# A change to a kernel

A Trainium2 kernel in raw Bass. Each change is traced through the code before it is run; then its result is given, and at the end why.

## The inputs

From the reference program:

~~~python
kernel_name = 'mk_metaformer_d2_conv_nhwc256_r2_0e1d6f'
~~~

The reference program's inputs, by name, type and shape:

~~~text
x: float32 [4, 32, 32, 128]
L0_conv_v_w: float32 [128, 256]
L0_conv_v_b: float32 [256]
L0_conv_qd_w: float32 [128, 144]
L0_conv_qd_b: float32 [144]
L0_conv_qs_w: float32 [128, 72]
L0_conv_qw_w: float32 [128, 72]
L0_conv_qw_b: float32 [72]
L0_conv_out_w: float32 [256, 128]
L0_conv_out_b: float32 [128]
L0_conv_prior: float32 [1, 1, 1, 1, 9, 2]
L0_conv_dscale: float32 [1, 1, 1, 8, 1, 1]
L0_ffn_gate_w: float32 [128, 8]
L0_ffn_gate_b: float32 [8]
L0_ffn_w1: float32 [8, 128, 512]
L0_ffn_b1: float32 [8, 512]
L0_ffn_w2: float32 [8, 512, 128]
L0_ffn_b2: float32 [8, 128]
L1_conv_Wqkv: float32 [128, 384]
L1_conv_bqkv: float32 [384]
L1_conv_rpb: float32 [8, 13, 13]
L1_conv_Wproj: float32 [128, 128]
L1_conv_bproj: float32 [128]
L1_ffn_gate_w: float32 [128, 8]
L1_ffn_gate_b: float32 [8]
L1_ffn_w1: float32 [8, 128, 512]
L1_ffn_b1: float32 [8, 512]
L1_ffn_w2: float32 [8, 512, 128]
L1_ffn_b2: float32 [8, 128]
~~~

## The kernel

This version passes the check below. Parts that the changes do not touch are left out, as marked.

~~~python
from contextlib import ExitStack
import numpy as np
import concourse.bass as bass
from concourse import mybir
ALU = mybir.AluOpType
ACT = mybir.ActivationFunctionType
AX = mybir.AxisListType
F32 = mybir.dt.float32
I32 = mybir.dt.int32
U32 = mybir.dt.uint32
P = 128
B, H, W, D = 4, 32, 32, 128
TILE_ROWS = P // W
TB = H // TILE_ROWS
NT = B * TB
G, C, K = 8, 32, 9
GK = G * K
CORNERS = 4
DG = G - 1
NQ = DG
QJ = K
PATCH = CORNERS * C
PADM = W + 1
PATCHES = H * W + PADM
MAX_SCALE = 6.0
CORNER_AT = [0, 1, W, W + 1]
VW, OFFW = G * C, GK * 4
E, F = 8, 512
FC = F // P
CAPACITY = -(-5 * B * H * W // (4 * E))
BIGGEST = float(np.finfo(np.float32).max)
NH, HD, WIN = 8, 16, 7
BLK = 4
NB = W // BLK
KW = BLK + WIN - 1
KK = KW * KW
HALO = WIN // 2
PH = H + 2 * HALO
RING = 1
QRING = 4
LEAD = TB + 1
PLEAD = 2
SRING = 4
MADE = 3
PLACES = ("norm", "turn", "offsets", "places", "corners")
class Steps:
    def __init__(self, sem, names):
        self.sem, self.names, self.at = sem, names.split(), 0
    def begin(self, eng, begun=0):
        eng.sem_inc(self.sem, (2 + begun) * len(self.names))
# ... lines 51 to 54 left out
    def done(self, name, turn):
        return self.sem, turn * len(self.names) + (2 * len(self.names) + self.names.index(name) + 1)
    def all(self, turn):
        return self.done(self.names[-1], turn)
class Landed:
    def __init__(self, sem, dmas=1, ahead=1):
        self.sem, self.dmas, self.ahead = sem, dmas, ahead
    def begin(self, eng, begun=0):
        eng.sem_inc(self.sem, 16 * self.dmas * (self.ahead + begun))
    def one(self):
        return self.sem, 16
    def through(self, turn):
        return self.sem, turn * (16 * self.dmas) + (1 + self.ahead) * 16 * self.dmas
def build(nc, x, v_w, v_b, qd_w, qd_b, qs_w, qw_w, qw_b, out_w, out_b, prior, dscale,
# ... lines 69 to 71 left out
    with ctx:
        def sb(name, shape, dt=F32):
            return ctx.enter_context(nc.sbuf_tensor(name, shape, dt))
        def sem(name):
            return ctx.enter_context(nc.semaphore(name))
        def bank(name):
            return ctx.enter_context(nc.psum_tensor(name, [P, 512], F32))
        patches = nc.dram_tensor("patches", (B * G * PATCHES, PATCH), F32, kind="Internal").ap()
        vpad = nc.dram_tensor("vpad", (B * PH, PH, D), F32, kind="Internal").ap()
        X = sb("X", [P, NT, D])
# ... lines 82 to 95 left out
        rows = sb("rows", [1, 2, D])
        w1 = [sb(f"w1_{n}", [D, E, F]) for n in range(2)]
        w2 = [sb(f"w2_{n}", [P, E * FC, D]) for n in range(2)]
        b1 = [sb(f"b1_{n}", [P, E * FC]) for n in range(2)]
# ... lines 100 to 107 left out
        bias = sb("bias", [P, 3, 3, KK])
        rank = sb("rank", [P, SRING, GK], U32)
        wq = sb("wq", [P, SRING, GK * CORNERS])
        spot = sb("spot", [P, SRING, 3, K])
        st_p, mv_p = sb("st_p", [P, NT, 6]), sb("mv_p", [P, NT, 2])
        rs_p = sb("rs_p", [P, NT])
        got = sb("got", [P, NQ, QJ * PATCH])
# ... lines 115 to 119 left out
        summed_T = sb("summed_T", [P, 2, P])
        st_m, mv_m, sd_m, rs_m = sb("st_m", [P, 6]), sb("mv_m", [P, 2]), sb("sd_m", [P, 2]), sb("rs_m", [P, 1])
        st_q, mv_q, sd_q, rs_q = sb("st_q", [P, 6]), sb("mv_q", [P, 2]), sb("sd_q", [P, 2]), sb("rs_q", [P, 1])
        xn_q, xt_q = sb("xn_q", [P, D]), sb("xt_q", [D, P])
        xn_m = [sb(f"xn_m{n}", [P, D]) for n in range(2)]
        xt_m = [sb(f"xt_m{n}", [D, P]) for n in range(2)]
        route_b = [sb(f"route{n}", [P, 7, E]) for n in range(2)]
        small = [sb(f"small{n}", [P, 6]) for n in range(2)]
        gate_T = [sb(f"gate_T{n}", [E, P]) for n in range(2)]
        share = [sb(f"share{n}", [P, D]) for n in range(2)]
        hid = sb("hid", [P, 2, FC, P])
        acc = sb("acc", [P, D])
        fin = sb("fin", [P, 3, D])
        QT = sb("QT", [P, QRING, NB, BLK * BLK])
        KT = sb("KT", [P, RING * PH, PH])
        vt = sb("vt", [P, D])
        soft = sb("soft", [P, 4, NB])
        turns = sb("turns", [P, 1024])
        qbd = turns[:, :].rearrange("p (j h q) -> p j h q", j=NB, h=NH)
        spread = turns[:, :].rearrange("p (c q) -> p c q", c=TB)
        PT = sb("PT", [P, NB, P])[:, :, :]
        OT = sb("OT", [P, NH, P])[:, :, :]
        OT_of = OT.rearrange("p h (a k w) -> p (h a) k w", a=BLK, k=2)
        vwin = sb("vwin", [P, NB, D])[:, :, :]
        prob = sb("prob", [P, NB, KK])[:, :, :]
        arena = sb("arena", [P, 4 * D + VW + OFFW + 17 * GK])
        cut = [0]
        def part(n):
            cut[0] += n
            return arena[:, cut[0] - n:cut[0]]
        xn_p, xt_p = part(D), part(P)
        xn_o, xt_o = part(D), part(P)
        vsb, osb = part(VW), part(OFFW)
        sg = part(GK)
        pp, fl, fr, fr0, tmp = (part(2 * GK) for _ in range(5))
        wlin = part(4 * GK)
        wyw = part(2 * GK)
        pint = wyw.bitcast(I32)
        first_xn = got[:, 3, :].rearrange("p (t d) -> p t d", t=LEAD)
        first_xt = got[:, 4, :].rearrange("p (t d) -> p t d", t=LEAD)
        first_vs = got[:, 1:3, :].rearrange("p q f -> p (q f)").rearrange("p (t f) -> p t f", f=VW)
        zeros = got[:, 0, 0:PATCHES]
        Z = [bank("Z0"), bank("Z1")]
        Y = [bank("Y0"), bank("Y1")]
        M = bank("M")
        N = [bank("N0"), bank("N1")]
        CV = bank("CV")
        RB = [CV, M]
        ALL = [*Z, *Y, M, *N, CV]
        x_in = [sem(f"x_in{part}") for part in range(2)]
        first_in = sem("first_in")
        place_in = sem("place_in")
        first_out = sem("first_out")
        const_in = sem("const_in")
        rpb_in = sem("rpb_in")
        edges_out = sem("edges_out")
        zeros_out = sem("zeros_out")
        zeros_set = sem("zeros_set")
        values_out = Landed(sem("values_out"), CORNERS)
        v_out = Landed(sem("v_out"), TILE_ROWS)
        v_in = Landed(sem("v_in"), KW)
        y_out = Landed(sem("y_out"))
        got_q = [Landed(sem(f"got_{q}"), QJ, ahead=0) for q in range(NQ)]
        setup = sem("setup")
        val_v = Steps(sem("val_v"), "xn vals dense")
        val_s = Steps(sem("val_s"), "xT")
        val_t = Steps(sem("val_t"), "xT vals")
        place_v = Steps(sem("place_v"), "xn offs e1 sig off pos clamp spot spotw int flt "
                        "above floor frac frac0 a0 in0 w0 a1 in1 w1 wy wq flc lin rank")
        place_s = Steps(sem("place_s"), "xT exp")
        place_t = Steps(sem("place_t"), "xT offs")
        dense_v = Steps(sem("dense_v"), "apart weigh m0 m1 m2 m3 m4 m5 m6 m7 m8")
        dense_s = Steps(sem("dense_s"), "abs tent s0 s1 out")
        dense_t = Steps(sem("dense_t"), "k0 k1 k2 k3 k4 k5 k6 k7 k8 look")
        ts = range(LEAD)
        first_v = Steps(sem("first_v"), " ".join([f"xn{t}" for t in ts] + [f"vals{t} dense{t}" for t in ts]))
        first_s = Steps(sem("first_s"), " ".join(f"xT{t}" for t in ts))
        first_t = Steps(sem("first_t"), " ".join([f"xT{t}" for t in ts] + [f"vals{t}" for t in ts]))
        measured = sem("measured")
        gath_g = Steps(sem("gath_g"), "c0 c1")
        conv_v = Steps(sem("conv_v"), " ".join(f"m{q} r{q}" for q in range(NQ)) + " add")
        conv_t = Steps(sem("conv_t"), "T proj")
        conv_s = Steps(sem("conv_s"), "T")
        route_v = [Steps(sem(f"route{n}_v"), "stats aggr eps rstd xn lg max neg eqd first hot rsum pos taken "
                         "kept gate") for n in range(2)]
        route_s = [Steps(sem(f"route{n}_s"), "std xT exp gT b2") for n in range(2)]
        route_t = [Steps(sem(f"route{n}_t"), "xT lg cum gT b2") for n in range(2)]
        exp_v = Steps(sem("exp_v"), "a0 a1 a2 a3 a4 a5 a6 a7 fin clip fpart hi sign x1 x2")
        exp_s = Steps(sem("exp_s"), "h0 h1 h2 h3 h4 h5 h6 h7")
        exp_t = Steps(sem("exp_t"), "z0 z1 y0 z2 y1 z3 y2 z4 y3 z5 y4 z6 y5 z7 y6 y7")
        qkv_v = Steps(sem("qkv_v"), "stats aggr eps rstd xn q k v")
        qkv_s = Steps(sem("qkv_s"), "std xT")
        qkv_t = Steps(sem("qkv_t"), "xT qkv")
        att_v = Steps(sem("att_v"), "qbd s0 s1 max neg rsum norm o1 add")
        att_s = Steps(sem("att_s"), "exp p0 p1 o0")
        att_t = Steps(sem("att_t"), "s0 s1 p0 p1 o proj")
        passed = sem("passed")
        block = ctx.enter_context(nc.Block())
        def slots(eng, conv, route, experts, close, qkv, attend, values, places, dense):
            def slot(i, u1, u0, u0_before, ends, qk, att, e1, val=True, place=True, final=False):
                last = NT - 1
                placed = place if not isinstance(i, int) else 0 < i <= NT - PLEAD
                tents = not final
                def beside_second(e):
                    if e == 0:
                        if qk:
                            close(u0_before, 0, i - 2)
                        if e1:
                            route("gate", 1, i - 4)
                        if ends:
                            conv("turn", i - 1, i - 1 + PLEAD if placed else last)
                    if e == 1:
                        if ends:
                            conv("project", i - 1)
                            route("stats", 0, i - 1)
                        if e1:
                            route("gate_T", 1, i - 4)
                        dense("make", i, range(0, 2))
                    if e == 2:
                        if qk:
                            qkv("stats", i - 2, u0_before)
                        if ends:
                            route("norm", 0, i - 1)
                        if e1:
                            route("share", 1, i - 4)
                        dense("sum", i, range(0, 2), i - 4 if att else None)
                        dense("make", i, range(2, 4))
                    if e == 3:
                        if ends:
                            route("turn", 0, i - 1, u0_before)
                        if qk:
                            qkv("norm", i - 2)
                        dense("sum", i, range(2, 4))
                        dense("make", i, range(4, 5))
                        if placed:
                            places("places", i - 1 + PLEAD)
                    if e == 4:
                        if ends:
                            route("logits", 0, i - 1, u0_before)
                        if qk:
                            qkv("turn", i - 2)
                        if placed:
                            places("corners", i - 1 + PLEAD)
                        if val:
                            values("norm", i + LEAD)
                        if place:
                            places("norm", i + PLEAD)
                        dense("sum", i, range(4, 5))
                        dense("make", i, range(5, 7))
                    if e == 5:
                        if ends:
                            route("gate", 0, i - 1)
                        if qk:
                            qkv("project", i - 2)
                        dense("sum", i, range(5, 7))
                        dense("make", i, range(7, 9))
                    if e == 6:
                        if ends:
                            route("gate_T", 0, i - 1)
                        conv(0, i)
                        dense("sum", i, range(7, 9))
                        dense("copy", i)
                    if e == 7:
                        if ends:
                            route("share", 0, i - 1)
                        conv(1, i)
                        dense("look", i)
                def beside_first(e):
                    if e == 0:
                        if e1:
                            close(u1, 1, i - 4)
                        if att:
                            attend("queries", i - 3, i - 2, i)
                        if val:
                            values("turn", i + LEAD, i - 1 if ends else None)
                        conv(2, i)
                    if e == 1:
                        if att:
                            attend("scores", i - 3)
                        if val:
                            values("values", i + LEAD)
                        conv(3, i)
                    if e == 2:
                        if att:
                            attend("weights", i - 3)
                        if place:
                            places("turn", i + PLEAD, (i + LEAD if val else last, i - 1))
                        conv(4, i)
                    if e == 3:
                        if att:
                            attend("turn", i - 3)
                        if place:
                            places("offsets", i + PLEAD)
                        conv(5, i)
                    if e == 4:
                        if att:
                            attend("values", i - 3)
                        if final:
                            conv(6, i)
                    if e == 5:
                        if att:
# ... lines 321 to 452 left out
                    route("logits", 1, last, u + 3)
            def beside_4(e):
                if e == 0:
                    close(u + 3, 1, last - 1)
                    route("gate", 1, last)
                if e == 1:
                    route("gate_T", 1, last)
                if e == 2:
                    route("share", 1, last)
            experts(u, 0, last, beside_0)
            experts(u + 1, 1, last - 3, beside_1)
            experts(u + 2, 1, last - 2, beside_2)
            experts(u + 3, 1, last - 1, beside_3)
            experts(u + 4, 1, last, beside_4)
            close(u + 4, 1, last)
        CONSTS = PLACE_CONSTS = 0
        @block.sync
        def _(sp):
            nonlocal CONSTS, PLACE_CONSTS
            values_out.begin(sp, begun=LEAD)
            for landed in (v_out, v_in, y_out):
                landed.begin(sp)
            xv = x.rearrange("b h w d -> (b h w) d").rearrange("(t p) d -> p t d", p=P)
            sp.dma_start(X[:, 0:LEAD, :], xv[:, 0:LEAD, :]).then_inc(x_in[0], 16)
            first = [(ident[:, :], c_ident), (wv[:, :], v_w), (vb[:, :], v_b.partition_broadcast(P))]
            for dst, src in first:
                sp.dma_start(dst, src, allow_slow_non_contiguous=True).then_inc(first_in, 16)
            place_loads = [
                (ob[:, 0:2 * GK], qd_b.partition_broadcast(P)),
                (ob[:, 3 * GK:], qw_b.partition_broadcast(P)),
                (sg[:, 0:G], dscale.rearrange("a b c g e f -> (a b c g e f)").partition_broadcast(P)),
                (pr[:, :], prior.rearrange("a b c e k t -> (a b c e k t)").partition_broadcast(P)),
                (wo[:, 0:2 * GK], qd_w), (wo[:, 2 * GK:3 * GK], qs_w), (wo[:, 3 * GK:], qw_w),
                (pos[:, :, :], c_pos), (base[:, :, :], c_base), (iota[:, :], c_iota),
            ]
            for dst, src in place_loads:
                sp.dma_start(dst, src, allow_slow_non_contiguous=True).then_inc(place_in, 16)
            PLACE_CONSTS = 16 * len(place_loads)
            sp.wait_ge(zeros_set, 1)
            pv = patches.rearrange("(n m) f -> n m f", m=PATCHES)
            for q, at in enumerate(CORNER_AT):
                for m0, m1 in ((0, PADM - at), (PATCHES - at, PATCHES)):
                    if m1 > m0:
                        sp.dma_start(pv[:, m0:m1, q * C:(q + 1) * C],
                                     zeros[0:B * G, 0:(m1 - m0) * C].rearrange("n (m c) -> n m c", c=C))\
                            .then_inc(edges_out, 16)
            for t in range(LEAD):
                sp.wait_ge(*first_v.done(f"vals{t}", 0))
                n0, m0 = t // TB * G, (t % TB) * P
                for q, at in enumerate(CORNER_AT):
                    dst = pv[n0:n0 + G, m0 + PADM - at:m0 + PADM - at + P, q * C:(q + 1) * C]
                    sp.dma_start(dst.rearrange("g m c -> m g c"),
                                 first_vs[:, t, :].rearrange("p (g c) -> p g c", g=G)).then_inc(first_out, 16)
            sp.dma_start(X[:, LEAD:NT, :], xv[:, LEAD:NT, :]).then_inc(x_in[1], 16)
            loads = [
                (heads[:, :], c_heads), (dec[:, :], c_dec), (tri[:, :], c_tri),
                (ow[:, :, :], out_w.rearrange("(n p) d -> p n d", p=P)),
                (rows[:, 0, :], out_b.unsqueeze(0)), (rows[:, 1, :], bproj.unsqueeze(0)),
                (wqkv[:, :], Wqkv), (wp[:, 0, :], Wproj),
                (bq[:, :], bqkv[0:2 * D].rearrange("(n p) -> p n", p=P)),
                (bv[:, :], bqkv[2 * D:3 * D].partition_broadcast(P)),
                (bias[:, :, :, :], c_mask),
            ]
            for n, (gate_w, gate_b, m1, mb1, m2, mb2) in enumerate(moe_weights):
                loads += [
                    (gw[n][:, :], gate_w), (gb[n][:, :], gate_b.partition_broadcast(P)),
                    (w1[n][:, :, :], m1.rearrange("e d f -> d e f")),
                    (b1[n][:, :], mb1.rearrange("e (c p) -> p (e c)", p=P)),
                    (w2[n][:, :, :], m2.rearrange("e (c p) d -> p (e c) d", p=P)),
                    (b2[n][:, :], mb2),
                ]
            for dst, src in loads:
                sp.dma_start(dst, src, allow_slow_non_contiguous=True).then_inc(const_in, 16)
            CONSTS = 16 * len(loads)
            for qi in range(BLK):
                for qj in range(BLK):
                    q = qi * BLK + qj
                    sp.dma_start(prob[q:P:BLK * BLK, 0, :].rearrange("h (a c) -> h a c", a=KW),
                                 rpb[:, HALO - qi:HALO - qi + KW, HALO - qj:HALO - qj + KW])\
                        .then_inc(rpb_in, 16)
            sp.wait_ge(setup, 3)
            halo_zeros = KT[:, :, :].rearrange("p a w -> p (a w)")
            halo = HALO * PH * D // (B * G)
            for b in range(B):
                for r0 in (b * PH, (b + 1) * PH - HALO):
                    sp.dma_start(vpad[r0:r0 + HALO, :, :].rearrange("r w d -> (r w d)")
                                 .rearrange("(p f) -> p f", f=halo), halo_zeros[0:B * G, 0:halo]).then_inc(zeros_out, 16)
                for w0 in (0, PH - HALO):
                    sp.dma_start(vpad[b * PH + HALO:b * PH + HALO + H, w0:w0 + HALO, :]
                                 .rearrange("r w d -> r (w d)"), halo_zeros[0:H, 0:HALO * D]).then_inc(zeros_out, 16)
            def store_values(t):
                sp.wait_ge(*val_v.done("vals", t))
                b, m0 = t // TB, (t % TB) * P
                for q, at in enumerate(CORNER_AT):
                    dst = pv[bass.ds(b * G, G), bass.ds(m0 + (PADM - at), P), q * C:(q + 1) * C]
                    sp.dma_start(dst.rearrange("g m c -> m g c"),
                                 vsb.rearrange("p (g c) -> p g c", g=G)).then_inc(*values_out.one())
            def store_v(t):
                sp.wait_ge(*qkv_v.done("v", t))
                r = (t // TB) * PH + (t % TB) * TILE_ROWS + HALO
                for a in range(TILE_ROWS):
                    sp.dma_start(vpad[bass.ds(r + a, 1), HALO:HALO + W, :].rearrange("o w d -> (o w) d"),
                                 vt[a * W:(a + 1) * W, :]).then_inc(*v_out.one())
            windows = bass.AP(tensor=vpad.tensor, offset=0, ap=[
                [PH * D, B * PH], [D, KW], [BLK * D, NB], [1, D]])
            def load_window(t, stored):
                sp.wait_ge(*v_out.through(stored))
                sp.wait_ge(*att_t.done("o", t - 1))
                r = (t // TB) * PH + (t % TB) * TILE_ROWS
                for a in range(KW):
                    sp.dma_start(vwin[a * KW:(a + 1) * KW, :, :],
                                 windows[bass.ds(r + a, 1), :, :, :].rearrange("o c j d -> (o c) j d"))\
                        .then_inc(*v_in.one())
            yv = out.rearrange("b h w d -> (b h w) d")
            def store_out(t, u):
                sp.wait_ge(*exp_v.all(u))
                sp.dma_start(yv[bass.ds(t * P, P), :], X[:, bass.ds(t, 1), :].rearrange("p o d -> p (o d)"))\
                    .then_inc(*y_out.one())
            def slot(i, u1, qk, att, e1, val=True):
                if qk:
                    store_v(i - 2)
                if att:
                    load_window(i - 3, i - 2 if not isinstance(i, int) or i - 2 < NT else NT - 1)
                if e1:
                    store_out(i - 4, u1)
                if val:
                    store_values(i + LEAD)
            for i in range(4):
                slot(i, None, i > 1, i > 2, False)
            with sp.Fori(4, NT - LEAD) as i:
                slot(i, i * 2 - 5, True, True, True)
            with sp.Fori(NT - LEAD, NT) as i:
                slot(i, i * 2 - 5, True, True, True, val=False)
            u = 2 * NT - 5
            store_v(NT - 2)
            load_window(NT - 3, NT - 2)
            store_v(NT - 1)
            load_window(NT - 2, NT - 1)
            store_out(NT - 4, u + 1)
            load_window(NT - 1, NT - 1)
            for k in range(3):
                store_out(NT - 3 + k, u + 2 + k)
            sp.wait_ge(*y_out.through(NT - 1))
        @block.gpsimd
        def _(pool):
            gath_g.begin(pool)
            pool.memset(zeros, 0.0).then_inc(zeros_set, 1)
            pool.wait_ge(edges_out, 16 * 6)
            pool.wait_ge(first_out, 16 * CORNERS * LEAD)
            parts = (range(0, NQ - 2), range(NQ - 2, NQ))
            for b in range(B):
                if b > 0:
                    pool.wait_ge(*values_out.through(b * TB + TB - 1))
                table = patches[0:(b + 1) * G * PATCHES, :]
                with pool.Fori(b * TB, (b + 1) * TB) as t:
                    pool.wait_ge(*place_v.done("rank", t))
                    for k, groups in enumerate(parts):
                        if k == 1:
                            pool.wait_ge(*conv_v.done(f"r{NQ - 1}", t - 1))
                        j0, j1 = groups[0] * QJ, (groups[-1] + 1) * QJ
                        rt = rank[:, bass.ds(t % SRING, 1), j0:j1].rearrange("p o j -> p (o j)")
                        pool.tensor_copy(ranks[:, groups[0]:groups[-1] + 1, :].rearrange("p q j -> p (q j)"), rt)\
                            .then_inc(*gath_g.step(f"c{k}"))
                        pool.wait_ge(*gath_g.done(f"c{k}", t))
                        for q in groups:
                            pool.wait_ge(*conv_v.done(f"r{q}", t - 1))
                            pool.sem_inc(passed, 1)
                            for j in range(QJ):
                                pool.indirect_dma_start(
                                    out=got[:, q, j * PATCH:(j + 1) * PATCH], out_offset=None, in_=table,
                                    in_offset=bass.IndirectOffsetOnAxis(ap=ranks[:, q, j:j + 1], axis=0),
                                ).then_inc(*got_q[q].one())
                    for q in parts[0]:
                        pool.wait_ge(*got_q[q].through(t))
        @block.vector
        def _(v):
            for s in (val_v, val_s, val_t):
                s.begin(v, begun=LEAD)
            for s in (first_v, place_v, dense_v, conv_v, *route_v, exp_v, qkv_v, att_v):
                s.begin(v)
            def values(part, t, before=None):
                d, s = val_v.done, val_v.step
                if part == "norm":
                    xt = X[:, bass.ds(t, 1), :].rearrange("p o d -> p (o d)")
                    v.wait_ge(*val_t.done("xT", t - 1))
                    v.tensor_scalar(xn_p, xt, mv_p[:, bass.ds(t, 1), 0:1].rearrange("p o a -> p (o a)"),
                                    rs_p[:, bass.ds(t, 1)], ALU.subtract, ALU.mult).then_inc(*s("xn"))
                if part == "values":
                    v.wait_ge(*val_t.done("vals", t))
                    v.wait_ge(*values_out.through(t - 1))
                    v.tensor_tensor(vsb, CV[:, P:P + VW],
                                    vb[:, :], ALU.add).then_inc(*s("vals"))
                    v.tensor_tensor(v_dense[:, bass.ds(t, 1), :].rearrange("p o f -> p (o f)"),
                                    CV[:, P + DG * C:P + VW], vb[:, DG * C:VW], ALU.add).then_inc(*s("dense"))
            def places(part, t, before=None):
                d, s = place_v.done, place_v.step
                if part == "norm":
                    xt = X[:, bass.ds(t, 1), :].rearrange("p o d -> p (o d)")
                    v.wait_ge(*place_t.done("xT", t - 1))
                    v.tensor_scalar(xn_o, xt, mv_p[:, bass.ds(t, 1), 0:1].rearrange("p o a -> p (o a)"),
                                    rs_p[:, bass.ds(t, 1)], ALU.subtract, ALU.mult).then_inc(*s("xn"))
                if part == "offsets":
                    v.wait_ge(*place_t.done("offs", t))
                    v.tensor_tensor(osb, CV[:, 0:OFFW], ob[:, :], ALU.add).then_inc(*s("offs"))
                if part == "places":
                    v.wait_ge(*place_s.done("exp", t))
                    v.tensor_scalar(sg, sg, 1.0, None, ALU.add).then_inc(*s("e1"))
                    v.wait_ge(*d("e1", t))
                    v.reciprocal(sg, sg).then_inc(*s("sig"))
                    v.wait_ge(*d("sig", t))
                    v.scalar_tensor_tensor(out=pp.rearrange("p (a j) -> p j a", a=2),
                                           in0=osb[:, 0:2 * GK].rearrange("p (j a) -> p j a", a=2),
                                           scalar=MAX_SCALE, in1=sg.unsqueeze(2).to_broadcast([P, GK, 2]),
                                           op0=ALU.mult, op1=ALU.mult).then_inc(*s("off"))
                    v.wait_ge(*d("off", t))
                    pt = pos[:, bass.ds(t, 1), :].rearrange("p o a -> p (o a)")
                    p2 = pp.rearrange("p (a j) -> p a j", a=2)
                    v.tensor_tensor(p2, p2, pt.unsqueeze(2).to_broadcast([P, 2, GK]), ALU.add).then_inc(*s("pos"))
                    v.wait_ge(*d("pos", t))
                    v.tensor_scalar(pp, pp, -2.0, float(W + 1), ALU.max, ALU.min).then_inc(*s("clamp"))
                    v.wait_ge(*d("clamp", t))
                    sp3 = spot[:, bass.ds(t % SRING, 1), :, :].rearrange("p o a k -> p (o a) k")
                    v.tensor_scalar(sp3[:, 0:2, :], p2[:, :, DG * K:GK], 1.0, None, ALU.mult).then_inc(*s("spot"))
                    v.tensor_scalar(sp3[:, 2:3, :], osb[:, 3 * GK + DG * K:4 * GK].unsqueeze(1), 1.0, None,
                                    ALU.mult).then_inc(*s("spotw"))
                    v.tensor_copy(pint, pp).then_inc(*s("int"))
                    v.wait_ge(*d("int", t))
                    v.tensor_copy(fl, pint).then_inc(*s("flt"))
                    v.wait_ge(*d("flt", t))
                    v.tensor_tensor(tmp, fl, pp, ALU.is_gt).then_inc(*s("above"))
                    v.wait_ge(*d("above", t))
                    v.tensor_tensor(fl, fl, tmp, ALU.subtract).then_inc(*s("floor"))
                    v.wait_ge(*d("floor", t))
                    v.tensor_tensor(fr, pp, fl, ALU.subtract).then_inc(*s("frac"))
                    v.wait_ge(*d("frac", t))
                    v.tensor_scalar(fr0, fr, -1.0, 1.0, ALU.mult, ALU.add).then_inc(*s("frac0"))
                if part == "corners":
                    w0, w1_ = wlin[:, 0:2 * GK], wlin[:, 2 * GK:4 * GK]
                    v.tensor_scalar(tmp, fl, float(W - 1), None, ALU.is_le).then_inc(*s("a0"))
                    v.wait_ge(*d("a0", t))
                    v.scalar_tensor_tensor(out=tmp, in0=fl, scalar=0.0, in1=tmp, op0=ALU.is_ge, op1=ALU.mult)\
                        .then_inc(*s("in0"))
                    v.wait_ge(*d("in0", t))
                    v.tensor_tensor(w0, tmp, fr0, ALU.mult).then_inc(*s("w0"))
                    v.wait_ge(*d("w0", t))
                    v.tensor_scalar(tmp, fl, float(W - 2), None, ALU.is_le).then_inc(*s("a1"))
                    v.wait_ge(*d("a1", t))
                    v.scalar_tensor_tensor(out=tmp, in0=fl, scalar=-1.0, in1=tmp, op0=ALU.is_ge, op1=ALU.mult)\
                        .then_inc(*s("in1"))
                    v.wait_ge(*d("in1", t))
                    v.tensor_tensor(w1_, tmp, fr, ALU.mult).then_inc(*s("w1"))
                    v.wait_ge(*d("w1", t))
                    wl = wlin.rearrange("p (s a j) -> p s a j", s=2, a=2)
                    wy3 = wyw.rearrange("p (s j) -> p s j", s=2)
                    v.tensor_tensor(wy3, wl[:, :, 1, :], osb[:, 3 * GK:4 * GK].unsqueeze(1).to_broadcast([P, 2, GK]),
                                    ALU.mult).then_inc(*s("wy"))
                    v.wait_ge(*d("wy", t))
                    w4 = wq[:, bass.ds(t % SRING, 1), :].rearrange("p o f -> p (o f)")
                    v.tensor_tensor(w4.rearrange("p (j y x) -> p j y x", y=2, x=2),
                                    wyw.rearrange("p (y j) -> p j y", y=2).unsqueeze(3)
                                    .to_broadcast([P, GK, 2, 2]),
                                    wl[:, :, 0, :].rearrange("p x j -> p j x").unsqueeze(2)
                                    .to_broadcast([P, GK, 2, 2]), ALU.mult).then_inc(*s("wq"))
                    v.tensor_scalar(tmp, fl, -1.0, float(W - 1), ALU.max, ALU.min).then_inc(*s("flc"))
                    v.wait_ge(*d("flc", t))
                    v.scalar_tensor_tensor(out=fr0[:, 0:GK], in0=tmp[:, GK:2 * GK], scalar=float(W),
                                           in1=tmp[:, 0:GK], op0=ALU.mult, op1=ALU.add).then_inc(*s("lin"))
                    v.wait_ge(*d("lin", t))
                    bs = base[:, bass.ds(t // TB, 1), :].rearrange("p o g -> p (o g)")
                    rt = rank[:, bass.ds(t % SRING, 1), :].rearrange("p o j -> p (o j)")
                    v.tensor_tensor(rt.rearrange("p (g k) -> p g k", g=G),
                                    fr0[:, 0:GK].rearrange("p (g k) -> p g k", g=G),
                                    bs.unsqueeze(2).to_broadcast([P, G, K]), ALU.add).then_inc(*s("rank"))
            def dense(part, t, ks=(), before=None):
                d, s = dense_v.done, dense_v.step
                if part == "apart":
                    sp3 = spot[:, bass.ds(t % SRING, 1), 0:2, :].rearrange("p o a k -> p (o a) k")
                    v.wait_ge(*d("m8", t - 1))
                    v.tensor_tensor(tent[:, :, :, :].rearrange("p a k w -> p (a k) w"),
                                    iota[:, :].unsqueeze(1).to_broadcast([P, 2 * K, W]),
                                    sp3.rearrange("p a k -> p (a k)").unsqueeze(2).to_broadcast([P, 2 * K, W]),
                                    ALU.subtract).then_inc(*s("apart"))
                if part == "weigh":
                    v.wait_ge(*dense_s.done("tent", t))
                    wt = spot[:, bass.ds(t % SRING, 1), 2:3, :].rearrange("p o a k -> p (o a k)")
                    v.tensor_tensor(tent[:, 1, :, :], tent[:, 1, :, :],
                                    wt.unsqueeze(2).to_broadcast([P, K, W]), ALU.mult).then_inc(*s("weigh"))
                if part == "make":
                    for k in ks:
                        v.wait_ge(*(dense_t.done(f"k{k - MADE}", t) if k >= MADE else
                                    dense_t.done(f"k{k - MADE + K}", t - 1)))
                        if k == 0:
                            v.wait_ge(*d("weigh", t))
                        v.tensor_tensor(made[:, k % MADE, :].rearrange("p (y x) -> p y x", y=H),
                                        tent[:, 1, k, :].unsqueeze(2).to_broadcast([P, H, W]),
                                        tent[:, 0, k, :].unsqueeze(1).to_broadcast([P, H, W]), ALU.mult)\
                            .then_inc(*s(f"m{k}"))
            def measure(t0, t1, first):
                v.wait_ge(x_in[t0 // LEAD], 16)
                for t in range(t0, t1):
                    v.bn_stats(st_p[:, t, :], X[:, t, :]).then_inc(measured, 1)
                n = t1 - t0
                for t in range(t0, t1):
# ... lines 756 to 768 left out
            for t in range(LEAD):
                v.wait_ge(*first_t.done(f"vals{t}", 0))
                bank = ALL[t % len(ALL)]
                v.tensor_tensor(first_vs[:, t, :], bank[:, 0:VW], vb[:, :], ALU.add)\
                    .then_inc(*first_v.step(f"vals{t}"))
                v.tensor_tensor(v_dense[:, t, :], bank[:, DG * C:VW], vb[:, DG * C:VW], ALU.add)\
# ... lines 775 to 802 left out
            def conv(part, t, placed=None):
                d, s = conv_v.done, conv_v.step
                if isinstance(part, int):
                    q = part
                    if q == 0:
                        v.wait_ge(*place_v.done("wq", t))
                        v.wait_ge(*conv_t.done("T", t - 1))
                    g3 = got[:, q, :].rearrange("p (j c) -> p j c", c=C)
                    wj = wq[:, bass.ds(t % SRING, 1), q * QJ * CORNERS:(q + 1) * QJ * CORNERS]\
                        .rearrange("p o f -> p (o f)")
                    v.wait_ge(*got_q[q].through(t))
                    v.tensor_tensor(g3, g3, wj.unsqueeze(2).to_broadcast([P, QJ * CORNERS, C]), ALU.mult)\
                        .then_inc(*s(f"m{q}"))
                    v.wait_ge(*d(f"m{q}", t))
# ... lines 817 to 823 left out
            def route(part, n, t, freed=None, after=None):
                d, s = route_v[n].done, route_v[n].step
                xt = X[:, bass.ds(t, 1), :].rearrange("p o d -> p (o d)")
                lg, eqd, hot, ps, kept, gate = (route_b[n][:, k, :] for k in range(6))
                if part == "stats":
                    v.wait_ge(*(conv_v, att_v)[n].all(t))
                    v.sem_inc(passed, 1)
                    v.bn_stats(st_m[:, :], xt).then_inc(*s("stats"))
                    v.wait_ge(*d("stats", t))
                    v.sem_inc(passed, 1)
                    v.bn_aggr(mv_m[:, :], st_m[:, :]).then_inc(*s("aggr"))
                    v.wait_ge(*d("aggr", t))
                    v.tensor_scalar(sd_m[:, 0:1], mv_m[:, 1:2], 1e-5, None, ALU.add).then_inc(*s("eps"))
                if part == "norm":
                    v.wait_ge(*route_s[n].done("std", t))
                    v.reciprocal(rs_m[:, :], sd_m[:, 1:2]).then_inc(*s("rstd"))
                    v.wait_ge(*d("rstd", t))
                    v.tensor_scalar(xn_m[n][:, :], xt, mv_m[:, 0:1], rs_m[:, 0:1], ALU.subtract, ALU.mult)\
                        .then_inc(*s("xn"))
                if part == "logits":
                    v.wait_ge(*route_t[n].done("lg", t))
                    v.tensor_tensor(lg, RB[n][:, 128:136], gb[n][:, :], ALU.add).then_inc(*s("lg"))
                    v.wait_ge(*d("lg", t))
                    v.tensor_reduce(small[n][:, 0:1], lg, AX.X, ALU.max).then_inc(*s("max"))
                    v.wait_ge(*d("max", t))
                    v.tensor_scalar(small[n][:, 1:2], small[n][:, 0:1], -1.0, None, ALU.mult).then_inc(*s("neg"))
                    v.scalar_tensor_tensor(out=eqd, in0=lg, scalar=small[n][:, 0:1], in1=dec[:, :],
                                           op0=ALU.is_equal, op1=ALU.mult).then_inc(*s("eqd"))
                    v.wait_ge(*d("eqd", t))
                    v.tensor_reduce(small[n][:, 2:3], eqd, AX.X, ALU.max).then_inc(*s("first"))
                    v.wait_ge(*d("first", t))
                    v.tensor_scalar(hot, eqd, small[n][:, 2:3], None, ALU.is_equal).then_inc(*s("hot"))
                if part == "gate":
                    v.wait_ge(*route_s[n].done("exp", t))
                    v.reciprocal(small[n][:, 4:5], small[n][:, 3:4]).then_inc(*s("rsum"))
                    v.wait_ge(*route_t[n].done("cum", t))
                    v.tensor_tensor(ps, RB[n][:, 136:144], taken[n][:, :], ALU.add).then_inc(*s("pos"))
                    v.wait_ge(*d("pos", t))
                    v.tensor_tensor(taken[n][:, :], RB[n][:, 144:152], taken[n][:, :], ALU.add)\
                        .then_inc(*s("taken"))
                    v.scalar_tensor_tensor(out=kept, in0=ps, scalar=float(CAPACITY), in1=hot,
                                           op0=ALU.is_le, op1=ALU.mult).then_inc(*s("kept"))
                    v.wait_ge(*d("kept", t))
                    v.tensor_scalar(gate, kept, small[n][:, 4:5], None, ALU.mult).then_inc(*s("gate"))
# ... lines 868 to 906 left out
            def qkv(part, t, u=None, before=None):
                d, s = qkv_v.done, qkv_v.step
                xt = X[:, bass.ds(t, 1), :].rearrange("p o d -> p (o d)")
                if part == "stats":
                    v.wait_ge(*exp_v.all(u))
                    v.sem_inc(passed, 1)
                    v.bn_stats(st_q[:, :], xt).then_inc(*s("stats"))
                    v.wait_ge(*d("stats", t))
                    v.sem_inc(passed, 1)
                    v.bn_aggr(mv_q[:, :], st_q[:, :]).then_inc(*s("aggr"))
                    v.wait_ge(*d("aggr", t))
                    v.tensor_scalar(sd_q[:, 0:1], mv_q[:, 1:2], 1e-6, None, ALU.add).then_inc(*s("eps"))
                if part == "norm":
                    v.wait_ge(*qkv_s.done("std", t))
                    v.reciprocal(rs_q[:, :], sd_q[:, 1:2]).then_inc(*s("rstd"))
                    v.wait_ge(*d("rstd", t))
                    v.tensor_scalar(xn_q[:, :], xt, mv_q[:, 0:1], rs_q[:, 0:1], ALU.subtract, ALU.mult)\
                        .then_inc(*s("xn"))
                if part == "project":
                    r = t % QRING
                    v.wait_ge(*qkv_t.done("qkv", t))
                    v.tensor_scalar(QT[:, bass.ds(r, 1), :, :].rearrange("p o j (a c) -> p (o a) j c", a=BLK),
                                    M[:, 128:256].rearrange("p (a j c) -> p a j c", a=BLK, j=NB),
                                    bq[:, 0:1], HD ** -0.5, ALU.add, ALU.mult).then_inc(*s("q"))
                    kr = (t // TB) % RING * PH + (t % TB) * TILE_ROWS + HALO
                    v.tensor_scalar(KT[:, bass.ds(kr, TILE_ROWS), HALO:HALO + W],
                                    M[:, 256:384].rearrange("p (a w) -> p a w", a=TILE_ROWS),
                                    bq[:, 1:2], None, ALU.add).then_inc(*s("k"))
                    v.wait_ge(*v_out.through(t - 1))
                    v.tensor_tensor(vt[:, :], M[:, 384:512], bv[:, :], ALU.add).then_inc(*s("v"))
            def attend(part, t, after=None, looked=None):
# ... lines 938 to 945 left out
                if part == "scores":
                    row = (t % TB + (TB - 1)) // TB + (t % TB + 1) // TB
                    bt = bias[:, bass.ds(row, 1), :, :].rearrange("p o j k -> p (o j) k")
                    for k, blocks in enumerate((((0, 1, 0), (1, 4, 1)), ((4, 7, 1), (7, 8, 2)))):
# ... lines 950 to 979 left out
            def values(part, t, before=None):
                if part == "turn":
                    a.wait_ge(*val_t.done("xT", t))
                    a.activation(xt_p, CV[:, 0:P], ACT.Copy).then_inc(*val_s.step("xT"))
            def places(part, t, before=None):
                s = place_s.step
                if part == "turn":
                    a.wait_ge(*place_t.done("xT", t))
                    a.activation(xt_o, CV[:, 384:512], ACT.Copy).then_inc(*s("xT"))
                if part == "offsets":
                    a.wait_ge(*place_v.done("offs", t))
                    a.activation(sg, osb[:, 2 * GK:3 * GK], ACT.Exp, scale=-1.0).then_inc(*s("exp"))
            def dense(part, t, ks=(), before=None):
                s = dense_s.step
                if part == "apart":
                    a.wait_ge(*dense_v.done("apart", t))
                    flat = tent[:, :, :, :].rearrange("p a k w -> p (a k w)")
                    a.activation(flat, flat, ACT.Abs).then_inc(*s("abs"))
                    a.wait_ge(*dense_s.done("abs", t))
                    a.activation(flat, flat, ACT.Relu, scale=-1.0, bias=1.0).then_inc(*s("tent"))
                if part == "copy":
                    for k in range(2):
                        a.wait_ge(*dense_t.done("k8", t))
                        a.wait_ge(*dense_t.done("look", t - 1))
                        a.activation(spread[:, 4 * k:4 * k + 4, :].rearrange("p c q -> p (c q)"), N[k][:, :],
                                     ACT.Copy).then_inc(*s(f"s{k}"))
                if part == "look":
                    a.wait_ge(*dense_t.done("look", t))
                    a.wait_ge(*conv_t.done("T", t - 1))
                    a.activation(summed[:, DG * C:VW], N[0][:, 0:C], ACT.Copy).then_inc(*s("out"))
# ... lines 1010 to 1028 left out
            def route(part, n, t, freed=None, after=None):
                s = route_s[n].step
                if part == "stats":
                    a.wait_ge(*route_v[n].done("eps", t))
                    a.activation(sd_m[:, 1:2], sd_m[:, 0:1], ACT.Sqrt).then_inc(*s("std"))
                if part == "turn":
                    a.wait_ge(*route_t[n].done("xT", t))
                    a.wait_ge(*exp_t.done("z7", freed))
                    a.activation(xt_m[n][:, :], RB[n][:, 0:P], ACT.Copy).then_inc(*s("xT"))
                if part == "logits":
                    a.wait_ge(*route_v[n].done("neg", t))
                    a.activation(route_b[n][:, 6, :], route_b[n][:, 0, :], ACT.Exp, bias=small[n][:, 1:2],
                                 accum_out=small[n][:, 3:4]).then_inc(*s("exp"))
                if part == "gate_T":
                    a.wait_ge(*route_t[n].done("gT", t))
                    a.activation(gate_T[n][:, :], RB[n][0:E, 152:280], ACT.Copy).then_inc(*s("gT"))
                if part == "share":
                    a.wait_ge(*route_t[n].done("b2", t))
                    a.activation(share[n][:, :], RB[n][:, 280:408], ACT.Copy).then_inc(*s("b2"))
# ... lines 1048 to 1060 left out
            def close(u, n, t):
                pass
            def qkv(part, t, u=None, before=None):
                s = qkv_s.step
                if part == "stats":
                    a.wait_ge(*qkv_v.done("eps", t))
                    a.activation(sd_q[:, 1:2], sd_q[:, 0:1], ACT.Sqrt).then_inc(*s("std"))
                if part == "turn":
                    a.wait_ge(*qkv_t.done("xT", t))
                    a.activation(xt_q[:, :], M[:, 0:P], ACT.Copy).then_inc(*s("xT"))
# ... lines 1071 to 1089 left out
        def _(pe):
            for s in (first_t, place_t, dense_t, conv_t, *route_t, exp_t, qkv_t, att_t):
                s.begin(pe)
            def values(part, t, before=None):
                s = val_t.step
                if part == "turn":
                    pe.wait_ge(*val_v.done("xn", t))
                    pe.wait_ge(*val_v.done("dense", t - 1))
                    if before is not None:
                        pe.wait_ge(*route_s[0].done("b2", before))
                    pe.transpose(CV[:, 0:P], xn_p, ident[:, :]).then_inc(*s("xT"))
                if part == "values":
                    pe.wait_ge(*val_s.done("xT", t))
                    pe.matmul(CV[:, P:P + VW], xt_p, wv[:, :], start=True, stop=True).then_inc(*s("vals"))
            def places(part, t, before=None):
                s = place_t.step
                if part == "turn":
                    pe.wait_ge(*place_v.done("xn", t))
                    pe.wait_ge(*val_v.done("dense", before[0]))
                    pe.wait_ge(*place_v.done("offs", t - 1))
                    pe.wait_ge(*route_s[0].done("b2", before[1]))
                    pe.transpose(CV[:, 384:512], xn_o, ident[:, :]).then_inc(*s("xT"))
                if part == "offsets":
                    pe.wait_ge(*place_s.done("xT", t))
                    pe.matmul(CV[:, 0:OFFW], xt_o, wo[:, :], start=True, stop=True).then_inc(*s("offs"))
            def dense(part, t, ks=(), before=None):
                s = dense_t.step
                if part == "sum":
                    for k in ks:
                        pe.wait_ge(*dense_v.done(f"m{k}", t))
                        if k == 0:
                            pe.wait_ge(*dense_s.done("out", t - 1))
                            if before is not None:
                                pe.wait_ge(*att_v.done("add", before))
                        for c in range(TB):
                            ins = pe.matmul(N[c // 4][:, (c % 4) * P:(c % 4 + 1) * P],
                                            made[:, k % MADE, c * P:(c + 1) * P], ident[:, :],
                                            start=(k == 0 and c % 4 == 0), stop=(k == K - 1 and c % 4 == 3))
                        ins.then_inc(*s(f"k{k}"))
                if part == "look":
                    pe.wait_ge(*dense_s.done("s1", t))
                    for c in range(TB):
                        ins = pe.matmul(N[0][:, 0:C], spread[:, c, :],
                                        v_dense[:, bass.ds(t // TB * TB + c, 1), :].rearrange("p o c -> p (o c)"),
                                        start=(c == 0), stop=(c == TB - 1))
                    ins.then_inc(*s("look"))
            pe.wait_ge(first_in, 16 * 3)
# ... lines 1137 to 1170 left out
            def route(part, n, t, freed=None, after=None):
                s = route_t[n].step
                if part == "turn":
                    pe.wait_ge(*route_v[n].done("xn", t))
                    if n == 1:
                        pe.wait_ge(*route_s[n].done("b2", t - 1))
                        pe.wait_ge(*qkv_v.done("v", after))
                    pe.transpose(RB[n][:, 0:P], xn_m[n][:, :], ident[:, :]).then_inc(*s("xT"))
                if part == "logits":
                    pe.wait_ge(*route_s[n].done("xT", t))
                    pe.matmul(RB[n][:, 128:136], xt_m[n][:, :], gw[n][:, :], start=True, stop=True)\
                        .then_inc(*s("lg"))
                if part == "gate":
                    pe.wait_ge(*route_v[n].done("hot", t))
                    hot = route_b[n][:, 2, :]
                    pe.matmul(RB[n][:, 136:144], tri[:, :], hot, start=True, stop=True)
                    pe.matmul(RB[n][:, 144:152], ones[:, :], hot, start=True, stop=True).then_inc(*s("cum"))
                if part == "gate_T":
                    pe.wait_ge(*route_v[n].done("gate", t))
                    pe.matmul(RB[n][0:E, 152:280], route_b[n][:, 5, :], ident[:, :], start=True, stop=True)\
                        .then_inc(*s("gT"))
                if part == "share":
                    pe.wait_ge(*route_s[n].done("gT", t))
                    pe.matmul(RB[n][:, 280:408], gate_T[n][:, :], b2[n][:, :], start=True, stop=True)\
                        .then_inc(*s("b2"))
            def experts(u, n, t, beside):
                s = exp_t.step
                def up(e):
# ... lines 1199 to 1201 left out
                    for c in range(FC):
                        ins = pe.matmul(Z[e % 2][:, c * P:(c + 1) * P], w1[n][:, e, c * P:(c + 1) * P],
                                        xt_m[n][:, :], start=True, stop=True)
                    ins.then_inc(*s(f"z{e}"))
# ... lines 1206 to 1221 left out
            def qkv(part, t, u=None, before=None):
                s = qkv_t.step
                if part == "turn":
                    pe.wait_ge(*qkv_v.done("xn", t))
                    pe.wait_ge(*route_s[1].done("b2", t - 2 if before is None else before))
                    pe.transpose(M[:, 0:P], xn_q[:, :], ident[:, :]).then_inc(*s("xT"))
                if part == "project":
                    pe.wait_ge(*qkv_s.done("xT", t))
                    for n in range(2):
                        pe.matmul(M[:, (n + 1) * P:(n + 2) * P], wqkv[:, n * D:(n + 1) * D], xt_q[:, :],
                                  start=True, stop=True)
                    pe.matmul(M[:, 384:512], xt_q[:, :], wqkv[:, 2 * D:3 * D], start=True, stop=True)\
                        .then_inc(*s("qkv"))
            def attend(part, t, after=None, looked=None):
                s = att_t.step
                if part == "queries":
                    kr = (t // TB) % RING * PH + (t % TB) * TILE_ROWS
                    pe.wait_ge(*att_v.done("qbd", t))
                    pe.wait_ge(*qkv_v.done("k", after))
# ... lines 1241 to 1271 left out
def constants():
# ... lines 1273 to 1276 left out
    pos[:, :, 0] = (p % W)[:, None]
    pos[:, :, 1] = (p // W)[:, None] + (t % TB)[None, :] * TILE_ROWS
    base = np.broadcast_to(np.arange(B * G).reshape(B, G) * PATCHES + PADM, (P, B, G)).astype(f)
    q = p % (BLK * BLK)
    a = np.arange(KW)
    ok = []
    for at, blocks in ((q // BLK, (0, 1, TB - 1)), (q % BLK, (0, 1, NB - 1))):
        first = np.array([4 * k for k in blocks])
        key = first[None, :, None] - HALO + a[None, None, :]
# ... lines 1286 to 1295 left out
CONV = ["v_w", "v_b", "qd_w", "qd_b", "qs_w", "qw_w", "qw_b", "out_w", "out_b", "prior", "dscale"]
MOE = ["gate_w", "gate_b", "w1", "b1", "w2", "b2"]
ATT = ["Wqkv", "bqkv", "rpb", "Wproj", "bproj"]
# ... lines 1299 to 1303 left out
def kernel(**inputs):
# ... lines 1305 to 1308 left out
    for name, a in {**{k: np.asarray(v) for k, v in inputs.items()}, **constants()}.items():
        a = np.ascontiguousarray(a)
        arrays[f"in_{name}"] = a
        aps[name] = nc.dram_tensor(f"in_{name}", a.shape, mybir.dt.from_np(a.dtype), kind="ExternalInput").ap()
    out = nc.dram_tensor("out_0", (B, H, W, D), F32, kind="ExternalOutput").ap()
# ... lines 1314 to 1317 left out
~~~

## The check

Each version is built for the chip and then run in the instruction-level simulator with its race detector on. The run must end, and the outputs must be finite and agree with the reference within bounds. A version can fail by a data race, a semaphore race, a deadlock, NaN or inf, wrong values, a read of memory that it has not written, or a refusal by the build. The simulator fills memory that was never written with NaN and refuses most reads of bytes that still belong to an earlier tile.

## Change 1, to the kernel above

~~~diff
--- before.py
+++ after.py
@@ -169,7 +169,7 @@
         x_in = [sem(f"x_in{part}") for part in range(2)]
         first_in = sem("first_in")
         place_in = sem("place_in")
-        first_out = sem("first_out")
+        first_out = [sem(f"first_out{b}") for b in range(2)]
         const_in = sem("const_in")
         rpb_in = sem("rpb_in")
         edges_out = sem("edges_out")
@@ -258,14 +258,14 @@
                             route("logits", 0, i - 1, u0_before)
                         if qk:
                             qkv("turn", i - 2)
+                        dense("sum", i, range(4, 5))
+                        dense("make", i, range(5, 7))
                         if placed:
                             places("corners", i - 1 + PLEAD)
                         if val:
                             values("norm", i + LEAD)
                         if place:
                             places("norm", i + PLEAD)
-                        dense("sum", i, range(4, 5))
-                        dense("make", i, range(5, 7))
                     if e == 5:
                         if ends:
                             route("gate", 0, i - 1)
@@ -502,7 +502,7 @@
                 for q, at in enumerate(CORNER_AT):
                     dst = pv[n0:n0 + G, m0 + PADM - at:m0 + PADM - at + P, q * C:(q + 1) * C]
                     sp.dma_start(dst.rearrange("g m c -> m g c"),
-                                 first_vs[:, t, :].rearrange("p (g c) -> p g c", g=G)).then_inc(first_out, 16)
+                                 first_vs[:, t, :].rearrange("p (g c) -> p g c", g=G)).then_inc(first_out[t // TB], 16)
             sp.dma_start(X[:, LEAD:NT, :], xv[:, LEAD:NT, :]).then_inc(x_in[1], 16)
             loads = [
                 (heads[:, :], c_heads), (dec[:, :], c_dec), (tri[:, :], c_tri),
@@ -598,11 +598,13 @@
             gath_g.begin(pool)
             pool.memset(zeros, 0.0).then_inc(zeros_set, 1)
             pool.wait_ge(edges_out, 16 * 6)
-            pool.wait_ge(first_out, 16 * CORNERS * LEAD)
+            pool.wait_ge(first_out[0], 16 * CORNERS * TB)
             parts = (range(0, NQ - 2), range(NQ - 2, NQ))
             for b in range(B):
                 if b > 0:
                     pool.wait_ge(*values_out.through(b * TB + TB - 1))
+                if b == 1:
+                    pool.wait_ge(first_out[1], 16 * CORNERS)
                 table = patches[0:(b + 1) * G * PATCHES, :]
                 with pool.Fori(b * TB, (b + 1) * TB) as t:
                     pool.wait_ge(*place_v.done("rank", t))
~~~

### Trace

1. Hunks in order.
 - `first_out` changes from one semaphore to a list of two.
 - In `beside_second`, e == 4: `dense("sum", 4)` and `dense("make", 5..6)` move ahead of `places("corners")`, `values("norm")` and `places("norm")`. Touched, among others: `made`, `tent`, `tmp`, `wq`, `rank`, `xn_p`, `xn_o`.
 - On the sync queue, the store of `first_vs[:, t, :]` increments `first_out[t // TB]`.
 - On gpsimd, the opening wait becomes `first_out[0]` >= 16 * CORNERS * TB. A wait on `first_out[1]` >= 16 * CORNERS is added at b == 1.

2. Semaphore counts. H = 32 and TILE_ROWS = 4 give TB = 8 and LEAD = 9. For t = 0..7 the index is 0: 8 * 4 DMAs * 16 = 512, and the wait asks 16 * 4 * 8 = 512. For t = 8 the index is 1: 4 * 16 = 64, and the wait asks 64. Both waits are for full totals, so no partial completion can meet them. The b == 1 wait is a plain Python branch outside the `Fori` and runs once. One semaphore is added; the growth is small.

3. Reorder on vector. Does `make` at k = 5, 6 block? It waits for `dense_t` k2 and k3, which PE issues at e == 3 in `dense("sum", i, range(2, 4))`. Those need m2 and m3, made by vector at e == 2. None of that chain needs this slot's corners or either norm. `made` slots 5 % 3 = 2 and 6 % 3 = 0 are the ones k2 and k3 released. The `weigh` wait at k == 0 precedes on the same queue and covers `tent`.

4. Reorder, other side. `corners` starts by writing `tmp`, whose last reader is `floor`, already waited in `places`. `fr0` is read at `w0` after the wait on `in0`, a higher count than `frac0` on `place_v`. The makes touch none of `tmp`, `fl`, `fr`, `xn_p`, `xn_o`. Each Steps semaphore keeps its own name order: m5, m6 on `dense_v`; a0 through rank, then xn, on `place_v`. On PE and scalar the printed `places` and `values` have no branch for corners or norm, so sum 4 keeps its neighbours. `conv(0, i)` still waits for wq at e == 6. The reorder closes.

5. DRAM side of the split. Does the b = 0 gather read what the t = 8 stores write? For t = 8, `n0, m0 = t // TB * G, (t % TB) * P` gives n0 = 8, m0 = 0: rows n = 8..15 of `pv`. The table at b = 0 is `patches[0:(b + 1) * G * PATCHES, :]`, rows n = 0..7. They are disjoint. At b = 1 the table reaches n = 15, and the new wait stands before that loop. `patches` is ordered.

6. SBUF side. The stores read `first_vs[:, t, :]`, and `first_vs = got[:, 1:3, :]` flattened. QJ * PATCH = 9 * 128 = 1152, so two groups hold 2304 floats = 9 tiles of 256. Tile 8 lies at floats 2048..2303, which is `got[:, 2, 896:1152]`. The gathers write `out=got[:, q, j * PATCH:(j + 1) * PATCH]`; q = 2 with j = 7 and 8 covers 896..1023 and 1024..1151, exactly tile 8's bytes. `parts[0]` is range(0, 5), so q = 2 is issued in the first trip, at b = 0, t = 0.

7. What orders the t = 8 store's read before that gather's write? Pool's waits before it:
 - `zeros_set` is incremented by pool's own memset; pool has no wait on it.
 - `edges_out` >= 96 covers only the earlier border stores.
 - `first_out[0]` >= 512 covers tiles 0..7.
 - `place_v` rank(0) is a vector event; vector shows no wait on the store.
 - `gath_g` c0 is pool's own copy.
 - `conv_v` r2 at t = -1 is met by the initial `begin` counts.
 None is incremented by the t = 8 DMAs. Their only completion increment is `first_out[1]`, awaited by pool before b == 1, after all eight trips of b = 0.

8. Could another engine carry the completion indirectly? The list replaces the name, and the diff changes only pool's waits, so no other bare wait on `first_out` can remain. The sync queue issues `X[:, LEAD:NT, :]` afterwards, but issuing is not completing. A wait on `x_in[1]` concerns a different DMA; the preamble that might connect it to rank(0) is partly left out (measure). The Trainium skill's DMA page says the ordering an author has is the completion semaphore, and that nothing orders DMAs across the 16 engines. The gather also comes from another queue. The old count, 16 * 4 * 9 = 576, was what included this read.

9. Remaining scratch in `got`: `zeros` in q = 0 is covered by `edges_out`. `first_xn` and `first_xt` in q = 3, 4 are last read by PE for tile 8; the old wait covered this through vals8. Now only rank(0)'s place on the vector queue could, and the preamble is partly left out, so nothing further is claimed there.

10. Weighing. The reorder, the totals and the `patches` ranges hold. The lost edge between four stores reading `got[:, 2, 896:1152]` and the first trip's gathers at q = 2, j = 7 and 8 is present on every schedule. Values may well survive, since the store is issued early, but the accesses are unordered. The forecast is a data race reported between the tile 8 staging read and the first gather.

Verdict before the run: it fails with a data race (chance of passing: 5 in 100).

### Result

The version failed with a data race.

~~~text
RaceCondition: Single-core race (core 0)
WRITE(got) without proper synchronization with prior op READ(got) that updates first_out1 to 64, but this WRITE only waited on first_out1 >= 0. Both are SDMA packets (numbered per (queue, engine) ring, over the whole run, in the order their producers registered them): prior is packets on HWDGE queue of SP (qSPDynamicHW) engines 0,1,2,3,4,5,6,7,8,9,10,11,12,13,14,15 (#55 on engine 0); current is packets on SWDGE queue 0 (qPoolDynamic) engines 0,1,2,3,4,5,6,7,8,9,10,11,12,13,14,15 (#25 on engine 0): different DMA queues, and nothing but a waited semaphore orders packets across queues. Remedy: wa [cut]
Prior Instruction I-121 :  SP DMACopy out=[dt.float32@patches_set+1082464:[[128, 128], [135296, 8], [1, 32]]] in=[dt.float32@got_set+3200:[[8064, 128], [32, 8], [1, 32]]] queue=qSPDynamicHW mode=Copy oob_is_err=True cce_op=AluOpType.bypass single_packet=False ant_dge_precooked=True  update:S[first_out1]+=16
Current Instruction I-800 :  PL DMACopy out=[dt.float32@got_set+3200:[[8064, 128], [1, 128]]] in=[dt.float32@patches_set:[[128, 8456], [1, 128]], dt.uint32@ranks_set+25:[[63, 128], [1, 1]], R[Pool_last_index_798]] queue=qPoolDynamic mode=Copy oob_is_err=True cce_op=AluOpType.bypass single_packet=False ant_dge_precooked=False  update:S[got_2]+=16
  F
~~~

## Trying a fix

Steps 6 and 7 found this fault. I-121, the tile 8 store, reads `got` at 3200 = 2 * 1152 + 896; gather I-800 writes there (q = 2, j = 7) with `first_out1` awaited only to 0. The wait for 64 belongs before the first q = 2 gather.

~~~diff
--- before.py
+++ after.py
@@ -604,6 +604,4 @@
                 if b > 0:
                     pool.wait_ge(*values_out.through(b * TB + TB - 1))
-                if b == 1:
-                    pool.wait_ge(first_out[1], 16 * CORNERS)
                 table = patches[0:(b + 1) * G * PATCHES, :]
                 with pool.Fori(b * TB, (b + 1) * TB) as t:
@@ -618,4 +616,6 @@
                         pool.wait_ge(*gath_g.done(f"c{k}", t))
                         for q in groups:
+                            if b == 0 and q == 2:
+                                pool.wait_ge(first_out[1], 16 * CORNERS)
                             pool.wait_ge(*conv_v.done(f"r{q}", t - 1))
                             pool.sem_inc(passed, 1)
~~~

Pool now sees all 64 before any gather touches tile 8's bytes. The stores follow `vals8`, so the wait also orders the scratch at q = 3 and 4. Groups 0 and 1 need only tiles 0 to 7, and `patches` for b = 1 stays covered. The wait repeats with a constant count through b = 0, harmlessly. No printed line makes the stores depend on Pool's gathers, so a deadlock is unlikely; left-out preamble lines remain the risk. Chance of passing: 91 in 100.

The patched version passed the check.

The run confirms that the patched order removes the reported race and uncovers no other; the patched version was not run on a chip. The patch cures the fault and keeps the split and the reorder. It gives up part of the overlap: in the first trip only groups 0 and 1 can start before tile 8's stores complete, while q = 2 with j = 0 to 6, which misses those bytes, also waits. The reorder was not tested alone.

## Why change 1 failed

The deciding rule, given by the message and by the Trainium skill's DMA page, is that only a waited completion semaphore orders DMAs across queues. Before the change the single opening wait, `pool.wait_ge(first_out, 16 * CORNERS * LEAD)`, protected both ends of the tile 8 stores: their rows in `patches` and their source in `got`. The split by batch fitted the rows alone. On a chip nothing orders the pair either, so a late store could copy gathered rows into `patches`; neither run shows how often that would happen.

The trace in hindsight. The forecast was right; steps 6 and 7 decided it. One sentence of step 9 is too broad: it says that only rank(0)'s place could now cover both `first_xn` and `first_xt`. By the order of names in `first_t`, `first_t.done("vals7", 0)` counts every `xT` step. Vector waits for it before tile 7's values, and tile 7's stores are in the 512, so the PE reads of `first_xn` stay covered. Only tile 8's `first_xt`, read for `vals8`, lost that cover. Step 8's doubt about an indirect order through rank(0) rested on left-out preamble lines; the message settles it, since the checker found no ordering path. Step 9's doubt about `first_xt` in q = 4 also rested on left-out lines and is not settled by the message. The patched version does not have that doubt, because the wait before q = 2 counts stores issued after `first_v.done("vals8", 0)`, and Pool issues q = 4 later.

To carry over. When one completion wait is split or delayed by destination region, check also the source buffer of the DMAs it counted: whatever next overwrites those source bytes from another engine or another DMA queue must be ordered, by a wait of its own or through another waited step, after the completion of the DMAs that read them.
